# A change to a kernel

A Trainium2 kernel in Tile for eight cores. Each change is traced through the code before it is run; then its result is given, and at the end why.

## The inputs

From the reference program:

~~~python
kernel_name = 'mk_flamingo_gated_d1_seqx_r8_f7473f'
~~~

The reference program's inputs, by name, type and shape, before any split over the cores:

~~~text
x: bfloat16 [8, 256, 128]
ctx_512: bfloat16 [8, 64, 64]
g_xattn: bfloat16 [1]
g_ffn: bfloat16 [1]
L0_xattn_Wk: bfloat16 [128, 128]
L0_xattn_bk: bfloat16 [128]
L0_xattn_Wq: bfloat16 [128, 128]
L0_xattn_bq: bfloat16 [128]
L0_xattn_Wv: bfloat16 [128, 128]
L0_xattn_bv: bfloat16 [128]
L0_xattn_Wck: bfloat16 [64, 128]
L0_xattn_bck: bfloat16 [128]
L0_xattn_Wcq: bfloat16 [128, 128]
L0_xattn_bcq: bfloat16 [128]
L0_xattn_Wcv: bfloat16 [64, 128]
L0_xattn_bcv: bfloat16 [128]
L0_xattn_Wp: bfloat16 [128, 128]
L0_xattn_bp: bfloat16 [128]
L0_ffn_Wr: bfloat16 [128, 8]
L0_ffn_br: bfloat16 [8]
L0_ffn_ln_g: bfloat16 [128]
L0_ffn_ln_b: bfloat16 [128]
L0_ffn_W1: bfloat16 [8, 128, 512]
L0_ffn_b1: bfloat16 [8, 512]
L0_ffn_W2: bfloat16 [8, 512, 128]
L0_ffn_b2: bfloat16 [8, 128]
~~~

## The kernel

This version passes the check below.

~~~python
import numpy as np
from concourse import bass, mybir
F32, F16, B16 = mybir.dt.float32, mybir.dt.float16, mybir.dt.bfloat16
AF, OP = mybir.ActivationFunctionType, mybir.AluOpType
EPS = 1e-5
EPS2 = EPS * EPS / (1.0 + EPS)
CLN = float((1.0 + EPS) ** -0.5)
SHIFT = 3.5
SCALE = float(1.0 / np.sqrt(8.0))
ET = mybir.EngineType
BRANCH = [ET.PE, ET.Activation, ET.DVE, ET.Pool, ET.SP]
ALL_OK = 128
DVE_EXPERTS = (1, 3, 5, 7)
def input_shard_spec():
    s = ("core_a", "core_b", "hbm")
    return {"x": (s, None, None), "ctx_512": (s, None, None)}
def kernel(tc, ins, outs):
    from contextlib import ExitStack
    nc = tc.nc
    V, S, G, T = nc.vector, nc.scalar, nc.gpsimd, nc.tensor
    out = outs[0]
    var = (np.arange(128) // 8) % 4
    cf = np.zeros((128, 32), np.float32)
    for j in range(4):
        cf[:, j] = var == j
    cf[:, 4] = (var == 0) | (var == 1)
    cf[:, 5] = (var == 2) | (var == 3)
    for r in range(4):
        for p in range(2):
            cf[:, 17 + 2 * r + p] = (np.arange(128) // 32 == r) & (var % 2 == p)
        cf[:, 25 + r] = np.arange(128) // 32 == r
    cf[:, 8:16] = np.arange(8)[None]
    cf[:, 16] = -SHIFT
    c16 = np.eye(128, dtype=np.float16)
    thr = np.empty((128, 2, 32), np.float32)
    for t in range(2):
        thr[:, t, 0:16] = (2.0**-15 * (np.arange(128) + 128 * t + 1))[:, None]
        thr[:, t, 16:32] = 2.0**-15 * 64
    thr_d = nc.inline_tensor(thr, name="thr")
    cf_d = nc.inline_tensor(cf, name="cf")
    id32_d = nc.inline_tensor(np.eye(128, dtype=np.float32), name="id32")
    c16_d = nc.inline_tensor(c16, name="c16")
    W = {k: ins["L0_xattn_" + k] for k in ("Wk", "Wq", "Wv", "Wck", "Wcq", "Wcv", "Wp")}
    bia = {k: ins["L0_xattn_" + k] for k in ("bk", "bq", "bv", "bck", "bcq", "bcv", "bp")}
    Fn = {k: ins["L0_ffn_" + k] for k in ("Wr", "br", "ln_g", "ln_b", "W1", "b1", "W2", "b2")}
    with ExitStack() as es:
        cp = es.enter_context(tc.sbuf_pool(name="const", bufs=1))
        wk = es.enter_context(tc.sbuf_pool(name="work", bufs=2))
        pp = es.enter_context(tc.sbuf_pool(name="probs", bufs=16))
        hp = es.enter_context(tc.sbuf_pool(name="hid", bufs=6))
        sl = es.enter_context(tc.sbuf_pool(name="slow", bufs=1))
        ps = es.enter_context(tc.psum_pool(name="ps", bufs=4))
        pa = es.enter_context(tc.psum_pool(name="pa", bufs=1))
        pe = es.enter_context(tc.psum_pool(name="pe", bufs=2))
        def load(eng, shape, dtype, src, name):
            t = cp.tile(shape, dtype, name=name)
            eng.dma_start(out=t[:], in_=src)
            return t
        SY = nc.sync
        rows = cp.tile([6, 128], B16, name="rows")
        rb = cp.tile([1, 384], B16, name="rb")
        def row(eng, i, n):
            eng.dma_start(out=rows[i : i + 1, :], in_=n[:].unsqueeze(0))
        ms = tc.manual_schedule()
        ms.__enter__()
        x_sb = load(SY, [128, 2, 128], B16, ins["x"][0].rearrange("(t p) c -> p t c", p=128), "x_sb")
        k16 = load(S, [128, 128], F16, c16_d[:, :], "k16")
        row(G, 0, bia["bq"])
        wkk = load(SY, [128, 128], B16, W["Wk"][:, :], "wk")
        cst = load(S, [128, 32], F32, cf_d[:, :], "cst")
        row(G, 1, bia["bk"])
        wq = load(SY, [128, 128], B16, W["Wq"][:, :], "wq")
        row(G, 2, bia["bcq"])
        half = cp.tile([128, 2], F32, name="half")
        V.memset(half[:, 0:1], -0.5)
        V.memset(half[:, 1:2], 0.5)
        zf = cp.tile([128, 512], F16, name="zf")
        V.memset(zf[:], 0.0)
        warm = cp.tile([1, 2], F32, name="warm")
        S.activation(warm[:, 0:1], zf[0:1, 0:1], AF.Exp)
        ctx = load(S, [64, 64], B16, ins["ctx_512"][0], "ctx")
        wcq = load(SY, [128, 128], B16, W["Wcq"][:, :], "wcq")
        wck = load(S, [64, 128], B16, W["Wck"][:, :], "wck")
        row(G, 3, bia["bck"])
        wv = load(SY, [128, 128], B16, W["Wv"][:, :], "wv")
        wcv = load(S, [64, 128], B16, W["Wcv"][:, :], "wcv")
        gg = cp.tile([128, 2], B16, name="gg")
        id16 = k16[:]
        onec = cp.tile([128, 1], F16, name="onec")
        V.memset(onec[:], 1.0)
        ones = cp.tile([1, 128], F16, name="ones")
        V.memset(ones[:], 1.0)
        va = cp.tile([128, 2, 16, 9], F16, name="va")
        V.memset(va[:], 1.0)
        vcx = cp.tile([128, 4, 2, 2, 9], F16, name="vcx")
        V.memset(vcx[:], 0.0)
        V.memset(vcx[0:64, :, :, 0, 8:9], 1.0)
        V.memset(vcx[64:128, :, :, 1, 8:9], 1.0)
        zrow = cp.tile([1, 32, 9], B16, name="zrow")
        V.memset(zrow[:], 0.0)
        V.memset(zrow[:, :, 8:9], 1e-30)
        zrow = zrow[:].rearrange("p h d -> p (h d)")
        def warmup(dst, n):
            for _ in range(n):
                T.matmul(dst, zf[:, 0:128], zf[:], start=True, stop=True, skip_group_check=True)
        f_ps = ps.tile([128, 512], F32, name="f_ps", tag="s")
        warmup(f_ps[:], 8)
        st = cp.tile([128, 2, 6], F32, name="st")
        mv = [cp.tile([128, 2], F32, name=f"mv{t}") for t in range(2)]
        rs = [cp.tile([128, 2], F32, name=f"rs{t}") for t in range(2)]
        xn = [cp.tile([128, 128], F16, name=f"xn{t}") for t in range(2)]
        xnT = cp.tile([128, 256], F16, name="xnT")
        for t in range(2):
            V.bn_stats(st[:, t, :], x_sb[:, t, :])
            V.bn_aggr(mv[t][:], st[:, t, :])
            V.tensor_scalar(rs[t][:, 1:2], mv[t][:, 1:2], EPS, None, OP.add)
            G.tensor_tensor(rs[t][:, 0:1], rs[t][:, 1:2], half[:, 0:1], OP.pow)
        rT_ps = pe.tile([128, 6], F32, name="rT_ps", tag="y")
        T.matmul(rT_ps[:, 0:4], rows[0:4, :], id16[0:4, 0:4], start=True, stop=True)
        rowsT = cp.tile([128, 6], F32, name="rowsT")
        S.copy(rowsT[:, 0:4], rT_ps[:, 0:4])
        qmb = cp.tile([128, 2, 4, 128], F16, name="qmb")
        qm = [qmb[:, t] for t in range(2)]
        kT = cp.tile([128, 128], F16, name="kT")
        km = [cp.tile([128, 4, 128], F16, name=f"km{t}") for t in range(2)]
        qcm = cp.tile([128, 2, 256], F16, name="qcm")
        kcm = cp.tile([128, 8, 64], F16, name="kcm")
        for t in range(2):
            V.tensor_scalar(xn[t][:], x_sb[:, t, :], mv[t][:, 0:1], rs[t][:, 0:1], OP.subtract, OP.mult)
        def xpose(t):
            xT_ps = ps.tile([128, 128], F32, name=f"xT_ps{t}", tag="s")
            T.matmul(xT_ps[:], xn[t][:], id16, start=True, stop=True)
            S.copy(xnT[:, t * 128 : t * 128 + 128], xT_ps[:])
        def proj_qk(t):
            c = slice(t * 128, t * 128 + 128)
            if t == 0:
                q_ps = ps.tile([128, 128], F32, name="q_ps", tag="s")[:]
                k_ps = ps.tile([128, 128], F32, name="k_ps", tag="s")[:]
            else:
                q_ps, k_ps = A[1][:, 0:128], A[1][:, 128:256]
            T.matmul(q_ps, wq[:], xnT[:, c], start=True, stop=True, skip_group_check=True)
            T.matmul(k_ps, wkk[:], xnT[:, c], start=True, stop=True, skip_group_check=True)
            if t == 0:
                S.activation(kT[:], k_ps, AF.Identity, bias=rowsT[:, 1:2])
            return q_ps, k_ps
        def kmask(t, k_ps):
            V.scalar_tensor_tensor(
                km[t][:], k_ps.unsqueeze(1).to_broadcast([128, 4, 128]), rowsT[:, 1:2],
                cst[:, 25:29].unsqueeze(2).to_broadcast([128, 4, 128]), OP.add, OP.mult,
            )
        def qmask(t, q_ps):
            V.scalar_tensor_tensor(
                qm[t], q_ps.unsqueeze(1).to_broadcast([128, 4, 128]), rowsT[:, 0:1],
                cst[:, 0:4].unsqueeze(2).to_broadcast([128, 4, 128]), OP.add, OP.mult,
            )
        A = [pa.tile([128, 512], F32, name=f"A{t}") for t in range(2)]
        Y = [a[:, 0:288].rearrange("p (h d) -> p h d", d=9) for a in A]
        X2 = [a[:, 256:384] for a in A]
        xpose(0)
        q0_ps, k0_ps = proj_qk(0)
        qmask(0, q0_ps)
        kmask(0, k0_ps)
        xpose(1)
        cT_ps = pe.tile([64, 64], F32, name="cT_ps", tag="y")
        T.matmul(cT_ps[:], ctx[:], id16[0:64, 0:64], start=True, stop=True)
        ctxT = cp.tile([64, 2, 64], B16, name="ctxT")
        S.copy(ctxT[:], cT_ps[:].unsqueeze(1).to_broadcast([64, 2, 64]))
        G.dma_start(out=rb[:, 0:128], in_=bia["bv"][:].unsqueeze(0))
        G.dma_start(out=gg[:, 0:1], in_=ins["g_xattn"][:].unsqueeze(0).to_broadcast([128, 1]))
        G.dma_start(out=rb[:, 128:256], in_=bia["bcv"][:].unsqueeze(0))
        G.dma_start(out=gg[:, 1:2], in_=ins["g_ffn"][:].unsqueeze(0).to_broadcast([128, 1]))
        G.dma_start(out=rb[:, 256:384], in_=bia["bp"][:].unsqueeze(0))
        pbm = cp.tile([128, 4, 8, 8], F16, name="pbm")
        G.memset(pbm[:], 0.0)
        row2 = cp.tile([2, 128], B16, name="row2")
        SY.dma_start(out=row2[0:1, :], in_=Fn["ln_g"][:].unsqueeze(0))
        SY.dma_start(out=row2[1:2, :], in_=Fn["ln_b"][:].unsqueeze(0))
        b2r = load(G, [8, 128], B16, Fn["b2"][:, :], "b2r")
        wp = load(SY, [128, 128], B16, W["Wp"][:, :], "wp")
        wr = load(SY, [128, 8], B16, Fn["Wr"][:, :], "wr")
        brb = load(SY, [128, 8], B16, Fn["br"][:].unsqueeze(0).to_broadcast([128, 8]), "brb")
        id32 = load(SY, [128, 128], F32, id32_d[:, :], "id32")
        thr_sb = load(SY, [128, 2, 32], F32, thr_d[:, :, :], "thr_sb")
        b1r = load(SY, [8, 512], B16, Fn["b1"][:, :], "b1r")
        w1 = cp.tile([128, 8, 512], B16, name="w1")
        w2 = cp.tile([128, 8, 4, 128], B16, name="w2")
        for a in range(0, 8, 4):
            SY.dma_start(out=w1[:, a : a + 4, :], in_=Fn["W1"][a : a + 4].rearrange("e d f -> d e f"))
            SY.dma_start(
                out=w2[:, a : a + 4, :, :], in_=Fn["W2"][a : a + 4].rearrange("e (p c) d -> p e c d", c=4)
            )
        def proj_kc():
            kc_ps = pe.tile([128, 64], F32, name="kc_ps", tag="y")
            T.matmul(kc_ps[:], wck[:], ctxT[:, 0, :], start=True, stop=True)
            V.scalar_tensor_tensor(
                kcm[:], kc_ps[:].unsqueeze(1).to_broadcast([128, 8, 64]), rowsT[:, 3:4],
                cst[:, 17:25].unsqueeze(2).to_broadcast([128, 8, 64]), OP.add, OP.mult,
            )
        def proj_qc():
            qc_ps = A[0][:, 0:256]
            T.matmul(qc_ps, wcq[:], xnT[:], start=True, stop=True)
            return qc_ps
        def qcmask(t, qc_ps):
            c = slice(t * 128, t * 128 + 128)
            V.scalar_tensor_tensor(
                qcm[:, :, c], qc_ps[:, c].unsqueeze(1).to_broadcast([128, 2, 128]), rowsT[:, 2:3],
                cst[:, 4:6].unsqueeze(2).to_broadcast([128, 2, 128]), OP.add, OP.mult,
            )
        def proj_v(kb):
            v_ps = pe.tile([128, 128], F32, name="v_ps", tag="y")
            T.matmul(v_ps[:], ones[:], rb[:, 0:128], start=True, stop=False)
            T.matmul(v_ps[:], xnT[:, kb * 128 : kb * 128 + 128], wv[:], start=False, stop=True)
            V.tensor_copy(va[:, kb, :, 0:8], v_ps[:].rearrange("p (h d) -> p h d", d=8))
        def proj_vc():
            vc_ps = pe.tile([128, 128], F32, name="vc_ps", tag="y")
            T.matmul(vc_ps[:], ones[:], rb[:, 128:256], start=True, stop=False)
            T.matmul(vc_ps[:], ctxT[:].rearrange("c a k -> c (a k)"), wcv[:], start=False, stop=True)
            vcv = vc_ps[:].rearrange("p (ra s d) -> p ra s d", s=2, d=8)
            for s in range(2):
                pr = slice(64 * s, 64 * s + 64)
                V.tensor_copy(vcx[pr, :, :, s, 0:8].rearrange("p r a d -> p (r a) d"), vcv[pr, :, s, :])
        def soft(s_ps):
            p = pp.tile([128, 512], F16, name="p", tag="p")
            S.activation(p[:], s_ps[:], AF.Exp, bias=cst[:, 16:17], scale=SCALE)
            return p
        def sp_first():
            banks = [ps.tile([128, 512], F32, name="s_ps", tag="s") for _ in LO]
            for s_ps in banks:
                warmup(s_ps[:], 1)
            for r, s_ps in zip(LO, banks):
                g = slice(32 * r, 32 * r + 32)
                T.matmul(s_ps[:], kT[g, :], qm[0][g, :, :].rearrange("p j q -> p (j q)"), start=True, stop=True)
            res = [soft(s_ps) for s_ps in banks]
            for p in res:
                diag(p)
            return res
        def sp(t, kb, rr, dummy=0):
            res = []
            for r in rr:
                s_ps = ps.tile([128, 512], F32, name="s_ps", tag="s")
                warmup(s_ps[:], dummy)
                T.matmul(s_ps[:], km[kb][:, r, :], qm[t].rearrange("p j q -> p (j q)"), start=True, stop=True)
                res.append(soft(s_ps))
            return res
        def cpr(t):
            res = []
            for rr in ((0, 1), (2, 3)):
                s_ps = ps.tile([128, 512], F32, name="s_ps", tag="s")
                for i, r in enumerate(rr):
                    T.matmul(
                        s_ps[:, 256 * i : 256 * i + 256],
                        kcm[:, 2 * r : 2 * r + 2, :].rearrange("p a k -> p (a k)"),
                        qcm[:, :, t * 128 : t * 128 + 128],
                        start=True, stop=True,
                    )
                p = pp.tile([128, 512], F16, name="p", tag="p")
                S.activation(p[:], s_ps[:], AF.Exp, bias=cst[:, 16:17], scale=SCALE)
                res.append(p)
            return res
        def yzero(t):
            T.matmul(A[t][:, 0:288], ones[:], zrow, start=True, stop=False, skip_group_check=True)
        def pv_self(t, kb, r, p):
            for j in range(4):
                T.matmul(
                    Y[t][:, 4 * r + j, :], p[:, j * 128 : j * 128 + 128], va[:, kb, 4 * r + j, :],
                    start=False, stop=False, skip_group_check=True,
                )
        def pv_cross(t, P):
            for r in range(4):
                for a in range(2):
                    i = 16 + 4 * r + 2 * a
                    o = 256 * (r % 2) + 128 * a
                    T.matmul(
                        Y[t][:, i : i + 2, :], P[r // 2][:, o : o + 128], vcx[:, r, a, :, :],
                        start=False, stop=False, skip_group_check=True,
                    )
        def ynorm_a(t):
            rz = wk.tile([128, 32], F32, name="rz")
            V.reciprocal(rz[:], Y[t][:, :, 8])
            return rz
        ok = cp.tile([128, 2, 32], F16, name="ok")
        def flag(t, rz):
            w = wk.tile([128, 32], F32, name="w")
            V.tensor_tensor(w[:], rz[:], thr_sb[:, t, :], OP.mult)
            V.scalar_tensor_tensor(ok[:, t, :], rz[:], 1.0 / 6e4, w[:], OP.is_ge, OP.is_gt)
        def ynorm_b(t, rz):
            yn = wk.tile([128, 2, 128], F16, name="yn")
            V.tensor_tensor(
                yn[:].rearrange("p s (h d) -> p (s h) d", d=8), Y[t][:, :, 0:8],
                rz[:].unsqueeze(2).to_broadcast([128, 32, 8]), OP.mult,
            )
            return yn
        kept = {}
        def keep(t, name, shape, dtype):
            if (t, name) not in kept:
                kept[t, name] = cp.tile(shape, dtype, name=f"{name}_{t}")
            return kept[t, name]
        def ytrans(t, yn):
            T.matmul(A[t][:, 0:128], yn[:, 0, :], id16, start=True, stop=False, skip_group_check=True)
            T.matmul(A[t][:, 0:128], yn[:, 1, :], id16, start=False, stop=False, skip_group_check=True)
            for lhsT, rhs in ((id16, x_sb[:, t, :]), (ones[:], bpt[:])):
                T.matmul(X2[t], lhsT, rhs, start=False, stop=False, skip_group_check=True)
            yT = keep(t, "yT", [128, 128], F16)
            if t == 0:
                V.tensor_scalar(yT[:], A[t][:, 0:128], th[:, 0:1], None, OP.mult)
            else:
                S.activation(yT[:], A[t][:, 0:128], AF.Copy, scale=th[:, 0:1])
            return yT
        def yproj(t, yT):
            T.matmul(X2[t], yT[:], wp[:], start=False, stop=False, skip_group_check=True)
        def norm_a(t):
            s6 = keep(t, "s6", [128, 6], F32)
            m2 = keep(t, "m2", [128, 2], F32)
            V.bn_stats(s6[:], X2[t])
            V.bn_aggr(m2[:], s6[:])
            ve = keep(t, "ve", [128, 2], F32)
            V.tensor_scalar(ve[:, 0:1], m2[:, 1:2], EPS2, None, OP.add)
            V.tensor_scalar(ve[:, 1:2], m2[:, 1:2], EPS, None, OP.add)
            r2 = keep(t, "r2", [128, 1], F32)
            r1 = keep(t, "r1", [128, 2], F32)
            G.tensor_tensor(r2[:], ve[:, 0:1], half[:, 0:1], OP.pow)
            G.tensor_tensor(r1[:, 0:1], ve[:, 1:2], half[:, 0:1], OP.pow)
            G.tensor_tensor(r1[:, 1:2], ve[:, 0:1], half[:, 1:2], OP.pow)
            rho = keep(t, "rho", [128, 1], F32)
            G.tensor_tensor(rho[:], r1[:, 0:1], r1[:, 1:2], OP.mult)
            return m2, r2, rho
        def zcalc(t, m2, r2):
            z = keep(t, "z", [128, 128], F32)
            V.tensor_scalar(z[:], X2[t], m2[:, 0:1], r2[:], OP.subtract, OP.mult)
            return z
        def zpose(t, z, z_ps=None):
            pool, tag = (ps, "s") if t == 0 else (pe, "y")
            z_ps = pool.tile([128, 136], F32, name="z_ps", tag=tag) if z_ps is None else z_ps
            T.transpose(z_ps[:, 0:128], z[:], id32[:])
            hT = keep(t, "hT", [128, 128], F16)
            zT = keep(t, "zT", [128, 128], F32)
            if t == 0:
                V.tensor_scalar(hT[:], z_ps[:, 0:128], lng[:], lnT[:, 1:2], OP.mult, OP.add)
            else:
                S.activation(hT[:], z_ps[:, 0:128], AF.Identity, bias=lnT[:, 1:2], scale=lng[:])
            S.copy(zT[:], z_ps[:, 0:128])
            return hT, z_ps, zT
        def zlog(z_ps, zT):
            lg_ps = z_ps[:, 128:136]
            T.matmul(lg_ps, zT[:], wr32[:], start=True, stop=True, skip_group_check=True)
            return lg_ps
        def route(t, lg_ps, rho):
            lg = keep(t, "lg", [128, 8], F32)
            V.scalar_tensor_tensor(lg[:], lg_ps, rho[:], brb[:], OP.mult, OP.add)
            mx = keep(t, "mx", [128, 8], F32)
            V.max(mx[:], lg[:])
            return lg, mx
        def route_i(t, lg, mx):
            ix = keep(t, "ix", [128, 8], mybir.dt.uint32)
            nm = keep(t, "nm", [128, 2], F32)
            V.tensor_scalar(nm[:, 0:1], mx[:, 0:1], -1.0, None, OP.mult)
            V.max_index(ix[:], mx[:], lg[:])
            ex = keep(t, "ex", [128, 8], F32)
            sm = keep(t, "sm", [128, 1], F32)
            S.activation(ex[:], lg[:], AF.Exp, bias=nm[:, 0:1], accum_out=sm[:])
            return ix, nm, sm
        def route_g(t, ix, nm, sm):
            V.tensor_copy(nm[:, 1:2], ix[:, 0:1])
            gt = keep(t, "gt", [128, 2], F32)
            V.reciprocal(gt[:, 0:1], sm[:])
            V.tensor_scalar(gt[:, 1:2], gt[:, 0:1], th[:, 1:2], None, OP.mult)
            gm = keep(t, "gm", [128, 8], F16)
            V.tensor_scalar(gm[:], cst[:, 8:16], nm[:, 1:2], gt[:, 1:2], OP.is_equal, OP.mult)
            return gm
        def bias2(t, gm):
            gT_ps = A[t][0:8, 128:256]
            T.matmul(gT_ps, gm[:], id16, start=False, stop=False, skip_group_check=True)
            gmT = wk.tile([8, 128], F16, name="gmT")
            S.copy(gmT[:], gT_ps)
            T.matmul(X2[t], gmT[:], b2c[:], start=False, stop=False, skip_group_check=True)
        U, H = {}, {}
        def up(t, e, hT):
            if (t, e) not in U:
                U[t, e] = ps.tile([128, 4, 128], F32, name="u", tag="s")
            u = U[t, e]
            for c in range(4):
                T.matmul(u[:, c, :], w1[:, e, c:512:4], hT[:], start=True, stop=True)
        def relu(t, e, cs=range(4)):
            u = U[t, e]
            if (t, e) not in H:
                H[t, e] = hp.tile([128, 4, 128], F16, name="h", tag="h")
            h = H[t, e]
            if e in DVE_EXPERTS:
                V.tensor_tensor(h[:], u[:], nb16[:, :, e].unsqueeze(2).to_broadcast([128, 4, 128]), OP.max)
            else:
                for c in cs:
                    S.activation(h[:, c, :], u[:, c, :], AF.Relu, bias=b1T[:, c, e : e + 1])
        def down(t, e, ye):
            h = H[t, e]
            for c in range(4):
                T.matmul(
                    ye[:, e % 4, :], h[:, c, :], w2[:, e, c, :], start=c == 0, stop=c == 3, skip_group_check=True
                )
        def gate_a(t, hf, ye, gm, eng=V):
            ym = wk.tile([128, 4, 128], F16, name="ym")
            eng.tensor_tensor(
                ym[:], ye[:], gm[:, 4 * hf : 4 * hf + 4].unsqueeze(2).to_broadcast([128, 4, 128]), OP.mult
            )
            return ym
        def gate_b(t, ym):
            for e in range(4):
                T.matmul(X2[t], id16, ym[:, e, :], start=False, stop=False, skip_group_check=True)
        def gate_c(t, ye, gm):
            for i in range(0, 4, 2):
                ym = wk.tile([128, 2, 128], F16, name="ymh")
                V.tensor_tensor(
                    ym[:], ye[:, i : i + 2, :], gm[:, 4 + i : 6 + i].unsqueeze(2).to_broadcast([128, 2, 128]), OP.mult
                )
                for e in range(2):
                    T.matmul(X2[t], id16, ym[:, e, :], start=False, stop=False, skip_group_check=True)
        def newye():
            return pe.tile([128, 4, 128], F32, name="ye", tag="y")
        def fin(t):
            ot = cp.tile([128, 128], B16, name=f"ot{t}")
            S.copy(ot[:], X2[t])
            return ot
        def diag(p):
            pv = p[:].rearrange("p (h q) -> p h q", h=4)
            G.affine_select(pv, pv, [[0, 4], [1, 128]], OP.is_ge, 0.0, base=0, channel_multiplier=-1)
        def slow():
            sa, sb, sc = (U[0, e][:].rearrange("p c q -> p (c q)") for e in (1, 2, 3))
            yf = sl.tile([128, 2, 2, 128], F16, name="yf")
            mask = sl.tile([128, 2, 256], F32, name="mask")
            V.memset(mask[:], 0.0)
            for t in range(2):
                G.affine_select(
                    mask[:, t, :], mask[:, t, :], [[-1, 256]], OP.is_ge, -1e30, base=128 * t, channel_multiplier=1
                )
            with tc.For_i(0, 2) as t:
                qs = sl.tile([128, 4, 128], F16, name="qs")
                V.tensor_copy(qs[:].unsqueeze(1), qmb[:, bass.ds(t, 1), :, :])
                qcs = sl.tile([128, 2, 128], F16, name="qcs")
                V.tensor_copy(qcs[:], qcm[:, :, bass.ds(t * 128, 128)])
                for r in range(4):
                    sm = sl.tile([128, 4, 256], F32, name="sm")
                    for jj, bank in enumerate((sa, sb)):
                        for j in range(2):
                            for kb in range(2):
                                o = 256 * j + 128 * kb
                                T.matmul(
                                    bank[:, o : o + 128], qs[:, 2 * jj + j, :], km[kb][:, r, :],
                                    start=True, stop=True, skip_group_check=True,
                                )
                        V.tensor_tensor(
                            sm[:, 2 * jj : 2 * jj + 2, :], bank.rearrange("p (j k) -> p j k", j=2),
                            mask[:, bass.ds(t, 1), :].to_broadcast([128, 2, 256]), OP.add,
                        )
                    for a in range(2):
                        T.matmul(
                            sa[:, 128 * a : 128 * a + 128], qcs[:, a, :],
                            kcm[:, 2 * r : 2 * r + 2, :].rearrange("p a k -> p (a k)"),
                            start=True, stop=True, skip_group_check=True,
                        )
                    cv = sa[:, 0:256].rearrange("p (j k) -> p j k", j=4)
                    m = sl.tile([128, 8], F32, name="m")
                    V.reduce_max(m[:, 0:4], sm[:], axis=mybir.AxisListType.X)
                    V.reduce_max(m[:, 4:8], cv, axis=mybir.AxisListType.X)
                    V.tensor_tensor(sm[:], sm[:], m[:, 0:4].unsqueeze(2).to_broadcast([128, 4, 256]), OP.subtract)
                    sx = sl.tile([128, 4, 64], F32, name="sx")
                    V.tensor_tensor(sx[:], cv, m[:, 4:8].unsqueeze(2).to_broadcast([128, 4, 64]), OP.subtract)
                    pw = sl.tile([128, 4, 256], F16, name="pw")
                    px = sl.tile([128, 4, 64], F16, name="px")
                    S.activation(pw[:], sm[:], AF.Exp, scale=SCALE)
                    S.activation(px[:], sx[:], AF.Exp, scale=SCALE)
                    y_ps = sc[:, 0:72].rearrange("p (h d) -> p h d", d=9)
                    T.matmul(sc[:, 0:72], ones[:], zrow[:, 0:72], start=True, stop=False, skip_group_check=True)
                    for kb in range(3):
                        n = 4 if kb < 2 else 2
                        for j in range(n):
                            src = (
                                pw[:, j, kb * 128 : kb * 128 + 128]
                                if kb < 2
                                else px[:, 2 * j : 2 * j + 2, :].rearrange("p a k -> p (a k)")
                            )
                            T.matmul(
                                sb[:, 128 * j : 128 * j + 128], src, id16, start=True, stop=True, skip_group_check=True
                            )
                        pt = sl.tile([128, 4, 128], F16, name="pt")
                        S.copy(pt[:, 0:n, :], sb[:, 0 : 128 * n].rearrange("p (j q) -> p j q", j=n))
                        for j in range(n):
                            dst, rhs = (
                                (y_ps[:, j, :], va[:, kb, 4 * r + j, :])
                                if kb < 2
                                else (y_ps[:, 4 + 2 * j : 6 + 2 * j, :], vcx[:, r, j, :, :])
                            )
                            T.matmul(dst, pt[:, j, :], rhs, start=False, stop=False, skip_group_check=True)
                    rx = sl.tile([128, 8], F32, name="rx")
                    V.reciprocal(rx[:], y_ps[:, :, 8])
                    for i in range(2):
                        V.tensor_tensor(
                            yf[:, bass.ds(t, 1), i, 32 * r : 32 * r + 32].rearrange("p o (h d) -> p (o h) d", d=8),
                            y_ps[:, 4 * i : 4 * i + 4, 0:8],
                            rx[:, 4 * i : 4 * i + 4].unsqueeze(2).to_broadcast([128, 4, 8]), OP.mult,
                        )
            for t in range(2):
                yproj(t, ytrans(t, yf[:, t]))
            n = norm_a(0)
            h0, *zz = zpose(0, zcalc(0, *n[:2]), sa[:, 0:136])
            route_i(0, *route(0, zlog(*zz), n[2]))
            for e in range(4):
                up(0, e, h0)
            relu(0, 0)
            relu(0, 1)
        LO, HI = (0, 1), (2, 3)
        P0 = sp_first()
        proj_kc()
        qc_ps = proj_qc()
        P0 += sp(0, 0, HI)
        qcmask(0, qc_ps)
        q1_ps, k1_ps = proj_qk(1)
        every = [cp.tile([128, 8, 128], B16, name=f"every{t}") for t in range(2)]
        qmask(1, q1_ps)
        kmask(1, k1_ps)
        for p in P0[2:]:
            diag(p)
        wr32 = cp.tile([128, 8], F32, name="wr32")
        G.tensor_copy(wr32[:], wr[:])
        C0 = cpr(0)
        qcmask(1, qc_ps)
        proj_v(0)
        proj_vc()
        th = cp.tile([128, 2], F32, name="th")
        S.activation(th[:], gg[:], AF.Tanh)
        bpt = cp.tile([1, 128], F16, name="bpt")
        V.tensor_scalar(bpt[:], rb[:, 256:384], th[0:1, 0:1], None, OP.mult)
        P11 = sp(1, 1, LO, dummy=1)
        yzero(0)
        for r in LO:
            pv_self(0, 0, r, P0[r])
        P11 += sp(1, 1, HI)
        for p in P11:
            diag(p)
        lnT = cp.tile([128, 2], F32, name="lnT")
        l_ps = pe.tile([128, 34], F32, name="l_ps", tag="y")
        ln_ps, b1_ps = l_ps[:, 0:2], l_ps[:, 2:34].rearrange("p (c e) -> p c e", c=4)
        T.matmul(ln_ps, row2[:], id16[0:2, 0:2], start=True, stop=True, skip_group_check=True)
        for c in range(4):
            T.matmul(b1_ps[:, c, :], b1r[:, c:512:4], id16[0:8, 0:8], start=True, stop=True, skip_group_check=True)
        for r in HI:
            pv_self(0, 0, r, P0[r])
        pv_cross(0, C0)
        P10 = sp(1, 0, LO)
        yzero(1)
        V.tensor_copy(lnT[:], ln_ps)
        b1T = cp.tile([128, 4, 8], F32, name="b1T")
        V.tensor_copy(b1T[:], b1_ps)
        rz0 = ynorm_a(0)
        yn0 = ynorm_b(0, rz0)
        nb16 = cp.tile([128, 4, 8], F16, name="nb16")
        V.tensor_scalar(nb16[:], b1T[:], -1.0, None, OP.mult)
        V.tensor_copy(pbm[:].rearrange("p c e k -> p c (e k)")[:, :, 0:64:9], b1T[:])
        lng = cp.tile([128, 1], F32, name="lng")
        V.tensor_scalar(lng[:], lnT[:, 0:1], CLN, None, OP.mult)
        proj_v(1)
        flag(0, rz0)
        yT0 = ytrans(0, yn0)
        P10 += sp(1, 0, HI[:1])
        yproj(0, yT0)
        n0 = norm_a(0)
        P10 += sp(1, 0, HI[1:])
        for r in LO:
            pv_self(1, 1, r, P11[r])
        C1 = cpr(1)
        cc = es.enter_context(
            tc.collective(replica_groups=[list(range(8))], shared_outs=[every[0][:], every[1][:]], sems=2)
        )
        for r in HI:
            pv_self(1, 1, r, P11[r])
        for r in LO:
            pv_self(1, 0, r, P10[r])
        b2f_ps = pe.tile([8, 192], F32, name="b2f_ps", tag="y")
        b2_ps, f_ps = b2f_ps[:, 0:128], b2f_ps[0:1, 128:192]
        T.matmul(b2_ps, id16[0:8, 0:8], b2r[:], start=True, stop=False, skip_group_check=True)
        def corr(es_):
            for e in es_:
                for c in range(4):
                    T.matmul(b2_ps, pbm[:, c, e, :], w2[:, e, c, :], start=False, stop=False, skip_group_check=True)
        corr(DVE_EXPERTS[:1])
        z0 = zcalc(0, *n0[:2])
        hT0, *zz = zpose(0, z0)
        for r in HI:
            pv_self(1, 0, r, P10[r])
        pv_cross(1, C1)
        rz1 = ynorm_a(1)
        corr(DVE_EXPERTS[1:2])
        up(0, 0, hT0)
        corr(DVE_EXPERTS[2:])
        yn1 = ynorm_b(1, rz1)
        flag(1, rz1)
        relu(0, 0, range(2))
        yT1 = ytrans(1, yn1)
        lg0 = zlog(*zz)
        T.matmul(f_ps, onec[:], ok[:].rearrange("p t h -> p (t h)"), start=False, stop=False, skip_group_check=True)
        up(0, 1, hT0)
        rt = route(0, lg0, n0[2])
        relu(0, 0, range(2, 4))
        fi = cp.tile([1, 1], mybir.dt.int32, name="fi")
        V.tensor_reduce(fi[:], f_ps, mybir.AxisListType.X, OP.min)
        yproj(1, yT1)
        ri = route_i(0, *rt)
        relu(0, 1)
        up(0, 2, hT0)
        up(0, 3, hT0)
        count = nc.values_load(fi[:], engines=BRANCH, min_val=0, max_val=128)
        with tc.If(count < ALL_OK, preferred_fallthrough_block=False):
            slow()
        n1 = norm_a(1)
        relu(0, 2)
        ye = newye()
        down(0, 0, ye)
        relu(0, 3)
        down(0, 1, ye)
        up(0, 4, hT0)
        relu(0, 4)
        z1 = zcalc(1, *n1[:2])
        up(0, 5, hT0)
        b2c = cp.tile([8, 128], F16, name="b2c")
        S.copy(b2c[:], b2_ps)
        gm0 = route_g(0, *ri)
        down(0, 2, ye)
        hT1, *zz = zpose(1, z1)
        down(0, 3, ye)
        relu(0, 5)
        up(0, 6, hT0)
        relu(0, 6)
        ym0 = gate_a(0, 0, ye, gm0)
        up(0, 7, hT0)
        lg1 = zlog(*zz)
        rt = route(1, lg1, n1[2])
        up(1, 0, hT1)
        relu(1, 0)
        ri = route_i(1, *rt)
        relu(0, 7)
        ye2 = newye()
        down(0, 4, ye2)
        down(0, 5, ye2)
        up(1, 1, hT1)
        relu(1, 1)
        gate_b(0, ym0)
        down(0, 6, ye2)
        up(1, 2, hT1)
        bias2(0, gm0)
        relu(1, 2)
        down(0, 7, ye2)
        ym0 = gate_a(0, 1, ye2, gm0)
        up(1, 3, hT1)
        ye = newye()
        down(1, 0, ye)
        relu(1, 3)
        up(1, 4, hT1)
        down(1, 1, ye)
        gm1 = route_g(1, *ri)
        gate_b(0, ym0)
        o0 = fin(0)
        cc.remote_dma_broadcast_einops(every[0][:], o0[:], remote_sem=cc.sems[0], repeat="R p f -> S p R f")
        relu(1, 4)
        up(1, 5, hT1)
        relu(1, 5)
        down(1, 2, ye)
        up(1, 6, hT1)
        down(1, 3, ye)
        ym2 = gate_a(1, 0, ye, gm1)
        bias2(1, gm1)
        relu(1, 6)
        up(1, 7, hT1)
        relu(1, 7)
        ye = newye()
        down(1, 4, ye)
        down(1, 5, ye)
        gate_b(1, ym2)
        down(1, 6, ye)
        down(1, 7, ye)
        gate_c(1, ye, gm1)
        o1 = fin(1)
        cc.remote_dma_broadcast_einops(every[1][:], o1[:], remote_sem=cc.sems[1], repeat="R p f -> S p R f")
        for t in range(2):
            cc.wait_inc(cc.sems[t], 16, acquire=[every[t][:]])
            SY.dma_start(
                out=out[:, t * 128 : t * 128 + 128, :].rearrange("r p c -> p r c"), in_=every[t][:]
            )
        ms.__exit__(None, None, None)
~~~

## The check

Each version is built for the chip and then run in the instruction-level simulator with its race detector on. The run must end, and the outputs must be finite and agree with the reference within bounds. A version can fail by a data race, a semaphore race, a deadlock, NaN or inf, wrong values, a read of memory that it has not written, or a refusal by the build. The simulator fills memory that was never written with NaN and refuses most reads of bytes that still belong to an earlier tile. Tile gives a tile its slot at its first write; tiles of one tag take their slots in the order in which the code first writes them, while other ready work may be reordered; a deadlock over slots is found when the kernel is built. The race detector takes semaphore waits and drains, with what follows from them, as order. Queue order serves between TensorE's matmuls and transposes, except in the row-tile case below; on another engine it does not order a compute instruction's write after an earlier compute instruction's read, whatever the distance. It also counts as data races, when nothing orders them, two engines on one PSUM bank and 32-partition quadrant, reads included; two matmuls from different row tiles of one tiling mode into one bank and quadrant; and two Pool instructions in which different Q7 cores both read or both write the same 16 partitions, the cores being counted from each operand's start partition. A wait on an engine's compute instruction covers its earlier compute instructions. Most reads of SBUF or PSUM bytes last written under another tensor's name are refused, padding included.

## Change 1, to the kernel above

~~~diff
--- before.py
+++ after.py
@@ -5,7 +5,7 @@
 EPS = 1e-5
 EPS2 = EPS * EPS / (1.0 + EPS)
 CLN = float((1.0 + EPS) ** -0.5)
-SHIFT = 3.5
+SHIFT = 4.0
 SCALE = float(1.0 / np.sqrt(8.0))
 ET = mybir.EngineType
 BRANCH = [ET.PE, ET.Activation, ET.DVE, ET.Pool, ET.SP]
~~~

### Trace

1. The diff has one hunk. `SHIFT = 3.5` becomes `SHIFT = 4.0`. It reaches the device only through `cf[:, 16] = -SHIFT`, so one column of the inline tensor `cf`, loaded as `cst`. No shape, tag, slot, bank, semaphore or instruction changes.

2. Users of the column. `soft` runs `S.activation(p[:], s_ps[:], AF.Exp, bias=cst[:, 16:17], scale=SCALE)`, and `cpr` runs the same line on the cross scores. Are both kinds of score moved together? Yes: each reads column 16, so every probability in P0, P10, P11, C0 and C1 is multiplied by exp(-0.5) ≈ 0.607. The Trainium skill's ScalarE page gives func(scale * in + bias), so the bias enters inside the exponential. -4.0 is exact in fp32.

3. Does the factor cancel? `pv_self` multiplies p by `va`, whose column 8 is 1.0 from `V.memset(va[:], 1.0)`; `pv_cross` uses `vcx`, whose column 8 is 1.0 on the matching half. So `Y[t][:, :, 8]` holds the sum of the same scaled p. `ynorm_b` multiplies columns 0:8 by the reciprocal of it. Numerator and sum both carry 0.607, and the ratio is unchanged up to rounding. The seed 1e-30 in `zrow` is negligible against sums near exp(-4) = 0.0183 and above.

4. Could the top of fp16 be hit? p reaches 65504 at a scaled score of about 11.09 + SHIFT: 14.59 before, 15.09 after. The margin widens, so no new inf arises at this end. Masked entries are replaced in `diag` by 0.0 as before.

5. Could the bottom be hit? An fp16 subnormal begins below 6.1e-5, ln of which is -9.70, so scores under -5.70 now give subnormals, where -6.20 was the bound. At score -6, p = exp(-10) = 4.5e-5; the spacing there is 2^-24, a half step 3e-8, a relative error near 7e-4. Such terms are tiny beside the others of a row. For query 0, with one key, p cancels against itself. The accuracy loss is not visible in a bf16 output.

6. Constants tied to the shift: does a threshold assume 3.5? `flag` forms w = rz * thr and then `(rz >= 1/6e4) > w`. It holds when Z <= 6e4 and Z > thr. For self heads thr = 2^-15 * (number of visible keys): 1 key at t=0 partition 0, 64 at partition 63, 256 at t=1 partition 127. For cross heads it is 2^-15 * 64. So the mean p must exceed 3.05e-5, with logarithm -10.40. Before, the mean exp(score) had to exceed exp(-6.90) = 0.0010; now exp(-6.40) = 0.0017. The thresholds describe the fp16 range of p and hold no copy of 3.5.

7. Which rows come nearest? Query 0, one key: the guard trips if its scaled score is under -6.40. The scores are dot products of 8 entries times `SCALE` = 1/sqrt(8), from layer-normed x; the weights are not printed, but for projections near unit size the scores have a spread near 1. A row in the strip from -6.90 to -6.40 would be rare.

8. If a row did fall there, the count minimum drops below `ALL_OK` = 128 and `slow()` runs. It does not use column 16: it subtracts `m` from `V.reduce_max` and calls Exp with `scale=SCALE` only. Its arithmetic is therefore independent of the shift, and it rewrites `yf`, `X2` and the group of t=0 experts in use. A flip would change the route rather than the intended values.

9. Timing and order: instruction stream, waits and slots are the same as before for the same branch. The column is written by the `cst` DMA before any read, unchanged. The value is data of an existing fp32 tensor, legal as a per-partition bias.

10. Weighing: the riskiest new quantity is the underflow margin of p, half a unit of exponent smaller; the test in `flag`, bound to 2^-15, closes it, with `slow()` behind. No hazard of order or memory is added. The forecast is that outputs agree and the version passes.

Verdict before the run: it passes the check (chance of passing: 96 in 100).

### Result

The version passed the check.

## Why change 1 passed

A near version produced NaN or inf:

~~~text
concourse.bass_interp.WorkerFailure: Worker process crashed during simulation: 1 (exit code 1), 2 (exit code 1), 3 (exit code 1), 4 (exit code 1), 5 (exit code 1), 6 (exit code 1), 7 (exit code 1), 8 (exit code 1)
Worker 1 raised bass_rust.NonfiniteError: p_260 has 65457 nonfinite elements, 99.87945556640625%
(The other workers' errors are in this exception's `raised`, and on stderr.)
~~~

From that version to this one:

~~~diff
--- before.py
+++ after.py
@@ -6,5 +6,5 @@
 EPS2 = EPS * EPS / (1.0 + EPS)
 CLN = float((1.0 + EPS) ** -0.5)
-SHIFT = -16.0
+SHIFT = 4.0
 SCALE = float(1.0 / np.sqrt(8.0))
 ET = mybir.EngineType
~~~

`SHIFT` enters only through `cf[:, 16] = -SHIFT`, the bias of both exponentials: `soft` and `cpr`. Each fp16 p is scaled by exp(-0.5), about 0.607. `pv_self` and `pv_cross` sum that p against the 1.0 entries in column 8 of `va` and `vcx`. `ynorm_b` multiplies by `V.reciprocal(rz[:], Y[t][:, :, 8])`, so the factor cancels up to rounding.

The easy break is the fp16 range of p. At `SHIFT = 4.0` it overflows only above a scaled score of 4 + ln 65504, about 15.09. At the low end, subnormals begin at -5.70.

The near version had `SHIFT = -16.0`, a bias of +16, so overflow begins at about -4.91. The message shows it: "p_260 has 65457 nonfinite elements", out of 128 × 512 = 65536, or 99.88%. That names a p tile, likely the first exponential written. The check stopped there, so `flag` and `slow()` could not help.

Rows whose sum is too small fail `flag`, whose lower limits are multiples of 2^-15; one such row sends its core through `slow()`, which recomputes all rows, takes its own maximum and does not read column 16. Whether any core took that path is not printed. The rule comes from the code, the fp16 range and the message; the Trainium skill's ScalarE page gives func(scale * in + bias).

On a chip. No chip run of this version is shown, and a pass in the simulator leaves that open.

The trace in hindsight. Steps 3 and 4 decided it: the factor cancels and the overflow bound moves from 14.59 to 15.09. Steps 5 and 6 recount correctly: subnormals below a score of -5.70, mean exp(score) limit exp(-6.40), about 0.0017.

Step 3 is false in "sums near exp(-4) = 0.0183 and above": a row with one key and a negative score has a smaller sum, and `flag` accepts sums down to just above 2^-15, about 3.05e-5. The seed 1e-30 is still negligible there.

Step 7's "spread near 1" was a guess, since the weights are not printed; step 5's "tiny beside the others of a row" was also not shown. Step 8 is loose in saying that `slow()` rewrites `yf`: that tile is made and first written inside `slow()`, and the fast path uses `yn`. The pass settles that outputs agree, but not which branch ran.

To carry over. When the constant shift of an fp16 softmax changes, check that numerator and sum carry the same factor, and recompute the scores at which the exponential overflows or falls under the fallback's threshold.
